# A change to a kernel

A Trainium2 kernel in Tile for eight cores. Each change is traced through the code before it is run; then its result is given, and at the end why.

## The inputs

From the reference program:

~~~python
kernel_name = 'mk_adaln_ffn_d1_seqx_r4_4a0a41'
~~~

The reference program's inputs, by name, type and shape, before any split over the cores:

~~~text
x: bfloat16 [2, 1024, 256]
cond_1024: bfloat16 [2, 256]
L0_cond_Wx: bfloat16 [256, 256]
L0_cond_Wh: bfloat16 [256, 256]
L0_cond_b: bfloat16 [256]
L0_ffn_gate_w: bfloat16 [8, 256]
L0_ffn_wg: bfloat16 [8, 1024, 256]
L0_ffn_wu: bfloat16 [8, 1024, 256]
L0_ffn_wd: bfloat16 [8, 256, 1024]
~~~

## The kernel

This version passes the check below.

~~~python
import concourse.bass as bass
from concourse import mybir
from concourse.libnrt import (
    PhysicalAddress,
    get_dma_mask_from_physical,
    logical_to_physical_core_id,
)
from concourse.masks import make_identity
BF = mybir.dt.bfloat16
FH = mybir.dt.float16
F32 = mybir.dt.float32
ACT = mybir.ActivationFunctionType
OP = mybir.AluOpType
AX = mybir.AxisListType
L = 4
WARM = 18
STEPS = WARM + L
NG = -(-STEPS // L)
HALO = 32
TT = 128
XC = HALO + TT + L
MAX_DEFECT = 2.0 ** -8
CAP = 96
BIG = 256
NARM = 128
def input_shard_spec():
    return {}
class Jobs(list):
    t = None
def _peer(arm, rank):
    base = arm.logical - arm.logical % 8
    phys = logical_to_physical_core_id(base + rank, arm.node_id_4, trn_type="TRN2")
    legal = get_dma_mask_from_physical(int(arm) % 128, phys)
    return PhysicalAddress.from_phys(phys, node_id=arm.node_id_4), legal
def _pick(legal, first, n):
    out, k = 0, 0
    engines = [e for e in range(16) if legal >> e & 1]
    for i in range(n):
        out |= 1 << engines[(first + i) % len(engines)]
    return out
def _die_exchange(tc, cc, sem, done, dst, src):
    for arm in tc.SwitchCoreId([mybir.EngineType.Pool], n=NARM):
        me = arm.logical % 8
        die = me & 4
        tr = []
        for j in range(4):
            pa, legal = _peer(arm, die + j)
            mask = 0xF << (4 * j)
            assert mask & legal == mask
            tr.append(
                bass.RemoteDMATransfer(
                    dma_engine_mask=mask,
                    srcs=[bass.Src(src(j))],
                    dsts=[bass.Dst(dst(me & 3), rid=pa.rid, pnc=pa.pnc, write_sem=sem.sem)],
                )
            )
        cc.remote_dma_fused(tr, local_sem=done)
ROWS = {
    0: [(0, 0, 96, 0)],
    1: [(0, 96, 32, 0), (1, 0, 64, 32)],
    2: [(1, 64, 64, 0), (2, 0, 32, 64)],
    3: [(2, 32, 96, 0)],
}
def _return_rows(tc, cc, sem, done, dst, src, to):
    share = 16 // len(to)
    for arm in tc.SwitchCoreId([mybir.EngineType.Pool], n=NARM):
        me = arm.logical % 8
        die = me & 4
        tr = []
        for n, j in enumerate(to):
            pa, legal = _peer(arm, die + j)
            first = n * share
            for m, (t, p0, rows, q0) in enumerate(ROWS[j]):
                cnt = share if len(ROWS[j]) == 1 else share * (1 if rows == 32 else 3) // 4
                mask = ((1 << cnt) - 1) << first
                first += cnt
                assert mask & legal == mask
                tr.append(
                    bass.RemoteDMATransfer(
                        dma_engine_mask=mask,
                        srcs=[bass.Src(src(t, p0, rows))],
                        dsts=[bass.Dst(dst(me & 3, q0, rows), rid=pa.rid, pnc=pa.pnc, write_sem=sem.sem)],
                    )
                )
        cc.remote_dma_fused(tr, local_sem=done)
def _dense_expert(tc, nc, d, er, hTs, wcol, acc, wn, wT, hidd, pa, wk, identb):
    for kind in range(2):
        nc.sync.dma_start(
            out=wn[kind][:], in_=d[kind][bass.ds(er, 1), :, :].rearrange("o (i p) h -> p (o i) h", p=128)
        )
    nc.sync.dma_start(
        out=wn[2][:], in_=d[2][bass.ds(er, 1), :, :].rearrange("o (t p) i -> p (o t) i", p=128)
    )
    for kind in range(3):
        for q in range(2):
            tpw = pa.tile([128, 1024], BF, name="tpwd", tag="A")
            for n in range(8):
                if kind < 2:
                    src_ = wn[kind][:, n, q * 128 : (q + 1) * 128]
                else:
                    it = q * 4 + n // 2
                    src_ = wn[2][:, n % 2, it * 128 : (it + 1) * 128]
                nc.tensor.transpose(tpw[:, n * 128 : (n + 1) * 128], src_, identb[:])
            nc.vector.tensor_copy(wT[kind][:, 0, q, :], tpw[:])
    wdT = wT[2][:, 0].rearrange("p q (i h) -> p (q i) h", h=256)
    for it in range(8):
        ps_ = []
        for kind in range(2):
            p_ = pa.tile([128, 256], F32, name="GU"[kind] + "d", tag="A")
            for k in range(2):
                nc.tensor.matmul(
                    p_[:], lhsT=wT[kind][:, 0, k, it * 128 : (it + 1) * 128], rhs=hTs[:, k, :],
                    start=(k == 0), stop=(k == 1),
                )
            ps_.append(p_)
        sgd = wk.tile([128, 256], BF, name="sgd")
        nc.scalar.activation(sgd[:], ps_[0][:], ACT.Silu)
        nc.vector.tensor_mul(hidd[:, it, :], ps_[1][:], sgd[:])
    for b in range(2):
        yp = pa.tile([128, 256], F32, name="ypd", tag="A")
        for it in range(8):
            nc.tensor.matmul(
                yp[:], lhsT=hidd[:, it, b * 128 : (b + 1) * 128], rhs=wdT[:, it, :],
                start=(it == 0), stop=(it == 7),
            )
        nc.vector.scalar_tensor_tensor(
            acc[:, b, :], yp[:], wcol(b), acc[:, b, :], op0=OP.mult, op1=OP.add
        )
def _exact(tc, nc, sb, pa, pb, wk, t, x, out, d, wn, wT, hidd):
    Wx, Wh, aug, gwTp, h0x, identb = t
    gwT = sb.tile([128, 2, 8], BF, name="gwTe")
    nc.vector.tensor_copy(
        gwT[:].rearrange("p k (j e) -> p k j e", e=2), gwTp[:].rearrange("p k (e j) -> p k j e", e=2)
    )
    Wh32 = sb.tile([128, 2, 256], F32, name="Wh32")
    nc.vector.tensor_copy(Wh32[:], Wh[:])
    hc = sb.tile([128, 2, 2], F32, name="hc")
    nc.vector.tensor_copy(hc[:], h0x[:, :, 32:34])
    io8 = sb.tile([128, 8], mybir.dt.int32, name="io8")
    nc.gpsimd.iota(io8[:], pattern=[[1, 8]], base=0, channel_multiplier=0)
    io8f = sb.tile([128, 8], F32, name="io8f")
    nc.vector.tensor_copy(io8f[:], io8[:])
    orow = sb.tile([1, 256], BF, name="orow")
    nc.vector.memset(orow[:], 1.0)
    xb = sb.tile([128, 2, 256], BF, name="xb")
    xTf = sb.tile([128, 2, 256], BF, name="xTf")
    XW = sb.tile([128, 2, 2, 128], F32, name="XW")
    hTf = sb.tile([128, 2, 2, 128], FH, name="hTf")
    m8f = sb.tile([128, 2, 8], F32, name="m8f")
    lsf = sb.tile([128, 2, 8], F32, name="lsf")
    ix = sb.tile([128, 2, 8], mybir.dt.uint32, name="ix")
    ixf = sb.tile([128, 2, 8], F32, name="ixf")
    pr = sb.tile([128, 2, 3], F32, name="pr")
    cw = sb.tile([128, 2, 8], F32, name="cw")
    one2 = sb.tile([128, 2, 8], F32, name="one2")
    acc = sb.tile([128, 2, 256], F32, name="acc2")
    ob = sb.tile([128, 2, 256], BF, name="ob")
    with tc.For_i(0, 8, 1) as i:
        nc.sync.dma_start(
            out=xb[:], in_=x[:, bass.ds(i * TT, TT), :].rearrange("b p d -> p b d")
        )
        tp = pb.tile([128, 2, 256], BF, name="tpf", tag="B")
        for k in range(2):
            for b in range(2):
                nc.tensor.transpose(
                    tp[:, k, b * TT : (b + 1) * TT], xb[:, b, k * 128 : (k + 1) * 128], identb[:]
                )
        nc.vector.tensor_copy(xTf[:], tp[:])
        for m in range(2):
            ms = slice(m * 128, (m + 1) * 128)
            px = pa.tile([128, 256], F32, name="px", tag="A")
            for k in range(2):
                nc.tensor.matmul(px[:], lhsT=Wx[:, k, ms], rhs=xTf[:, k, :], start=(k == 0), stop=False)
            nc.tensor.matmul(px[:], lhsT=aug[0:1, ms], rhs=orow[:], start=False, stop=True)
            nc.vector.tensor_copy(XW[:, m].rearrange("p b t -> p (b t)"), px[:])
        with tc.For_i(0, TT, 1) as tt:
            pz = pa.tile([128, 2, 2], F32, name="pz", tag="A")
            for m in range(2):
                for k in range(2):
                    nc.tensor.matmul(
                        pz[:, m, :], lhsT=Wh32[:, k, m * 128 : (m + 1) * 128], rhs=hc[:, k, :],
                        start=(m == 0 and k == 0), stop=(k == 1), skip_group_check=True,
                    )
            z = wk.tile([128, 2, 2], F32, name="z")
            nc.vector.tensor_add(z[:, :, :, None], pz[:, :, :, None], XW[:, :, :, bass.ds(tt, 1)])
            nc.scalar.activation(hc[:], z[:], ACT.Tanh)
            nc.vector.tensor_copy(hTf[:, :, :, bass.ds(tt, 1)], hc[:, :, :, None])
        lgf = pb.tile([128, 2, 8], F32, name="lgf", tag="B")
        for b in range(2):
            for k in range(2):
                nc.tensor.matmul(
                    lgf[:, b, :], lhsT=hTf[:, k, b, :], rhs=gwT[:, k, :],
                    start=(b == 0 and k == 0), stop=(k == 1), skip_group_check=True,
                )
        nc.vector.tensor_copy(lsf[:], lgf[:])
        for b in range(2):
            nc.vector.max(m8f[:, b, :], lsf[:, b, :])
            nc.vector.max_index(ix[:, b, :], m8f[:, b, :], lsf[:, b, :])
        nc.vector.tensor_copy(ixf[:], ix[:])
        nc.vector.tensor_sub(pr[:, :, 0], m8f[:, :, 0], m8f[:, :, 1])
        nc.scalar.activation(pr[:, :, 0], pr[:, :, 0], ACT.Tanh, scale=0.5)
        nc.vector.tensor_scalar(pr[:, :, 1], pr[:, :, 0], 0.5, 0.5, op0=OP.mult, op1=OP.add)
        nc.vector.tensor_scalar(pr[:, :, 2], pr[:, :, 0], -0.5, 0.5, op0=OP.mult, op1=OP.add)
        for b in range(2):
            nc.vector.tensor_scalar(
                one2[:, b, :], io8f[:], ixf[:, b, 1:2], pr[:, b, 2:3], op0=OP.is_equal, op1=OP.mult
            )
            nc.vector.tensor_scalar(
                cw[:, b, :], io8f[:], ixf[:, b, 0:1], pr[:, b, 1:2], op0=OP.is_equal, op1=OP.mult
            )
        nc.vector.tensor_add(cw[:], cw[:], one2[:])
        nc.vector.memset(acc[:], 0.0)
        with tc.For_i(0, 8, 1) as e:
            _dense_expert(
                tc, nc, d, e, hTf[:].rearrange("p k b t -> p k (b t)"),
                lambda b: cw[:, b, bass.ds(e, 1)], acc, wn, wT, hidd, pa, wk, identb,
            )
        nc.vector.tensor_add(ob[:], acc[:], xb[:])
        nc.sync.dma_start(
            out=out[:, bass.ds(i * TT, TT), :].rearrange("b p d -> p b d"), in_=ob[:]
        )
def kernel(tc, ins, outs):
    nc = tc.nc
    E = mybir.EngineType
    with (
        tc.sbuf_pool(name="sb", bufs=1) as sb,
        tc.sbuf_pool(name="wk", bufs=3) as wk,
        tc.psum_pool(name="pa", bufs=4) as pa,
        tc.psum_pool(name="pb", bufs=4) as pb,
        tc.manual_schedule(engines={E.PE, E.Activation, E.DVE, E.SP}),
    ):
        _body(tc, nc, ins, outs[0], sb, wk, pa, pb)
def _body(tc, nc, ins, out, sb, wk, pa, pb):
    x, cond = ins["x"], ins["cond_1024"]
    Wx_d, Wh_d, b_d = ins["L0_cond_Wx"], ins["L0_cond_Wh"], ins["L0_cond_b"]
    gw_d, wg_d, wu_d, wd_d = (
        ins["L0_ffn_gate_w"],
        ins["L0_ffn_wg"],
        ins["L0_ffn_wu"],
        ins["L0_ffn_wd"],
    )
    recv = [sb.tile([128, 4, 2, CAP], FH, name=f"recv{e}") for e in range(2)]
    yrecv = [sb.tile([CAP, 4, 256], BF, name=f"yrecv{e}") for e in range(2)]
    obuf = [[sb.tile([128, 2, 256], BF, name=f"obuf{q}{b}") for b in range(2)] for q in range(4)]
    chkb = sb.tile([128, 8, 12], FH, name="chkb")
    xm = sb.tile([128, 2, 256], BF, name="xm")
    xh = sb.tile([HALO, 2, 256], BF, name="xh")
    Wx = sb.tile([128, 2, 256], BF, name="Wx")
    Wh = sb.tile([128, 2, 256], BF, name="Wh")
    aug = sb.tile([128, 256], BF, name="aug")
    dumb = sb.tile([128, 512], BF, name="dumb")
    warm = sb.tile([128, 1], F32, name="warm")
    nc.vector.memset(warm[:], 0.0)
    nc.vector.memset(dumb[:], 0.0)
    nc.vector.memset(aug[:], 0.0)
    nc.scalar.activation(warm[:], warm[:], ACT.Silu)
    pid_s = nc.sync.partition_id()
    nc.sync.dma_start(
        out=xm[:], in_=x[:, bass.ds(pid_s * TT, TT), :].rearrange("b p d -> p b d")
    )
    hoff = nc.sync.snap(((pid_s + 7) & 7) * TT + (TT - HALO))
    nc.sync.dma_start(
        out=xh[:], in_=x[:, bass.ds(hoff, HALO), :].rearrange("b p d -> p b d")
    )
    nc.scalar.dma_start(out=Wx[:], in_=Wx_d.rearrange("(k p) h -> p k h", p=128))
    nc.scalar.dma_start(out=Wh[:], in_=Wh_d.rearrange("(k p) h -> p k h", p=128))
    def warm_pe(n, w=512):
        for i in range(n):
            nc.tensor.matmul(dps[:, 0:w], lhsT=dumb[:, 0:128], rhs=dumb[:, 0:w], start=True, stop=True)
    dps = pb.tile([128, 512], F32, name="dps", tag="B")
    warm_pe(6)
    warm_pe(1, 384)
    identb = sb.tile([128, 128], BF, name="identb")
    make_identity(nc, identb[:])
    nc.gpsimd.dma_start(out=aug[0:1, :], in_=b_d[None, :])
    small = sb.tile([2, 256], BF, name="small")
    nc.gpsimd.dma_start(out=small[:], in_=cond[:, :])
    gw = sb.tile([8, 256], BF, name="gw")
    nc.gpsimd.dma_start(out=gw[:], in_=gw_d[:, :])
    j_s = nc.sync.snap((pid_s & 3) * 2)
    wn = {}
    for e in range(2):
        for kind, d in ((0, wg_d), (1, wu_d)):
            t = sb.tile([128, 8, 256], BF, name=f"wn{kind}{e}")
            nc.sync.dma_start(
                out=t[:],
                in_=d[bass.ds(j_s + e, 1), :, :].rearrange("o (i p) h -> p (o i) h", p=128),
            )
            wn[kind, e] = t
        t = sb.tile([128, 2, 1024], BF, name=f"wn2{e}")
        nc.sync.dma_start(
            out=t[:],
            in_=wd_d[bass.ds(j_s + e, 1), :, :].rearrange("o (t p) i -> p (o t) i", p=128),
        )
        wn[2, e] = t
    cm = sb.tile([128, 2, 8], F32, name="cm")
    nc.vector.memset(cm[:], 0.0)
    nc.vector.memset(cm[:, 0, 1:8], 1.0)
    nc.vector.memset(cm[:, 1, 0:1], 1.0)
    ind = sb.tile([128, 2, XC], BF, name="ind")
    nc.vector.memset(ind[:], 0.0)
    nc.vector.memset(ind[0:1, :, :], 1.0)
    h0x = sb.tile([128, 2, 128], BF, name="h0x")
    nc.gpsimd.memset(h0x[:], 0.0)
    pid_v = nc.vector.partition_id()
    masks = sb.tile([128, 2], F32, name="masks")
    nc.vector.tensor_copy(masks[:], cm[:, :, bass.ds(pid_v, 1)].rearrange("p a b -> p (a b)"))
    nc.vector.tensor_scalar(
        ind[0:1, :, 0:HALO], ind[0:1, :, 0:HALO], masks[0:1, 0:1], None, op0=OP.mult
    )
    nc.vector.tensor_scalar(
        ind[32:34, :, HALO], identb[32:34, 32:34], masks[32:34, 1:2], None, op0=OP.mult
    )
    xT = sb.tile([128, 2, 2, XC], BF, name="xT")
    nc.gpsimd.memset(xT[:, :, :, HALO + TT :], 0.0)
    tri = sb.tile([128, 128], BF, name="tri")
    nc.gpsimd.memset(tri[:], 1.0)
    nc.gpsimd.affine_select(
        out=tri[:], in_=tri[:], pattern=[[1, 128]], compare_op=OP.is_gt, fill=0.0,
        base=0, channel_multiplier=-1,
    )
    nc.gpsimd.affine_select(
        out=tri[:], in_=tri[:], pattern=[[1, 128]], compare_op=OP.not_equal, fill=-float(BIG),
        base=0, channel_multiplier=-1,
    )
    ones = sb.tile([128, 128], BF, name="ones")
    nc.gpsimd.memset(ones[:], 1.0)
    nc.gpsimd.memset(chkb[:], 0.0)
    iota_i = sb.tile([128, CAP, 4], mybir.dt.int32, name="iota_i")
    nc.gpsimd.iota(iota_i[:], pattern=[[1, CAP], [0, 4]], base=-BIG, channel_multiplier=0)
    iota1 = sb.tile([128, CAP, 4], BF, name="iota1")
    nc.gpsimd.tensor_copy(iota1[:], iota_i[:])
    for q in range(4):
        for b in range(2):
            nc.gpsimd.memset(obuf[q][b][:], 0.0)
    for k in range(2):
        tp = pb.tile([128, 2, TT], BF, name="tpx", tag="B")
        for b in range(2):
            nc.tensor.transpose(tp[:, b, :], xm[:, b, k * 128 : (k + 1) * 128], identb[:])
        nc.vector.tensor_copy(xT[:, k, :, HALO : HALO + TT], tp[:])
    tph = pb.tile([128, 2, 2, HALO], BF, name="tph", tag="B")
    for k in range(2):
        for b in range(2):
            nc.tensor.transpose(
                tph[:, k, b, :], xh[:, b, k * 128 : (k + 1) * 128], identb[0:HALO, 0:HALO]
            )
    nc.vector.tensor_scalar(xT[:, :, 0, 0:HALO], tph[:, :, 0, :], masks[:, 0:1], None, op0=OP.mult)
    nc.scalar.activation(xT[:, :, 1, 0:HALO], tph[:, :, 1, :], ACT.Copy, scale=masks[:, 0:1])
    tp0 = pb.tile([128, 2, 2], BF, name="tp0", tag="B")
    for k in range(2):
        nc.tensor.transpose(tp0[:, k, :], small[0:2, k * 128 : (k + 1) * 128], identb[0:2, 0:2])
    nc.vector.tensor_copy(h0x[:, :, 32:34], tp0[:])
    h0m = sb.tile([128, 2, 2], BF, name="h0m")
    nc.vector.tensor_scalar(h0m[:], tp0[:], masks[:, 1:2], None, op0=OP.mult)
    def prefill(g):
        ps = [pa.tile([128, 2, TT], F32, name="ps", tag="A") for b in range(2)]
        w0 = HALO - WARM + L * g
        jobs = []
        for b in range(2):
            for src_ in (0, 1, 2):
                for m in range(2):
                    ms = slice(m * 128, (m + 1) * 128)
                    if src_ < 2:
                        lhsT, rhs = Wx[:, src_, ms], xT[:, src_, b, w0 : w0 + TT]
                    else:
                        lhsT, rhs = aug[:, ms], ind[:, b, w0 : w0 + TT]
                    def job(o=ps[b][:, m, :], lhsT=lhsT, rhs=rhs, first=(src_ == 0 and m == 0)):
                        nc.tensor.matmul(o, lhsT=lhsT, rhs=rhs, start=first, stop=False, skip_group_check=True)
                    jobs.append(job)
        return ps, jobs
    X0 = HALO - WARM + 2 * L
    XW = sb.tile([128, 2, 2, TT + L * (NG - 3)], F32, name="XW")
    def input_part():
        jobs = Jobs()
        xw = XW.shape[-1]
        for b in range(2):
            for src_ in (0, 1, 2):
                for m in range(2):
                    def job(b=b, src_=src_, m=m):
                        if src_ == 0 and m == 0:
                            jobs.t = pb.tile([128, 2, xw], F32, name="psx", tag="B")
                        ms = slice(m * 128, (m + 1) * 128)
                        if src_ < 2:
                            lhsT, rhs = Wx[:, src_, ms], xT[:, src_, b, X0 : X0 + xw]
                        else:
                            lhsT, rhs = aug[:, ms], ind[:, b, X0 : X0 + xw]
                        nc.tensor.matmul(
                            jobs.t[:, m, :], lhsT=lhsT, rhs=rhs, start=(src_ == 0 and m == 0),
                            stop=(src_ == 2), skip_group_check=True,
                        )
                        if src_ == 2 and m == 1:
                            nc.vector.tensor_copy(XW[:, b], jobs.t[:])
                    jobs.append(job)
        return jobs
    def bank(b, mark):
        t = pa.tile([128, 2, TT], F32, name="ps", tag="A")
        if mark:
            nc.tensor.matmul(
                t[:].rearrange("p m t -> p (m t)"), lhsT=dumb[:, 0:128], rhs=dumb[:, 0 : 2 * TT],
                start=True, stop=False, skip_group_check=True,
            )
        return t
    def fill(t, g, b):
        o = L * (g - 2)
        nc.vector.tensor_copy(t[:], XW[:, b, :, o : o + TT])
    def prefill0(b, s0, s1):
        t = pa.tile([128, 2, s1 - s0, TT // L], F32, name="ps0", tag="A")
        w0 = HALO - WARM
        for src_ in (0, 1, 2):
            for m in range(2):
                ms = slice(m * 128, (m + 1) * 128)
                if src_ < 2:
                    lhsT, rhs = Wx[:, src_, ms], xT[:, src_, b, w0 : w0 + TT]
                else:
                    lhsT, rhs = aug[:, ms], ind[:, b, w0 : w0 + TT]
                nc.tensor.matmul(
                    t[:, m], lhsT=lhsT,
                    rhs=rhs.rearrange("p (c s) -> p s c", s=L)[:, s0:s1, :],
                    start=(src_ == 0 and m == 0), stop=False, skip_group_check=True,
                )
        if s0 <= WARM % L < s1:
            for m in range(2):
                for k in range(2):
                    nc.tensor.matmul(
                        t[:, m, WARM % L - s0, WARM // L : WARM // L + 1],
                        lhsT=Wh[:, k, m * 128 : (m + 1) * 128],
                        rhs=h0m[:, k, b : b + 1], start=False, stop=False, skip_group_check=True,
                    )
        return [t[:, :, s, :] for s in range(s1 - s0)]
    def step_of(t, s):
        return t.rearrange("p m (c s) -> p m c s", s=L)[:, :, :, s]
    tpg = pb.tile([128, 2, 8], BF, name="tpg", tag="B")
    for k in range(2):
        nc.tensor.transpose(tpg[:, k, :], gw[:, k * 128 : (k + 1) * 128], identb[0:8, 0:8])
    warm_pe(1, 128)
    first = [prefill0(b, 0, 1) for b in range(2)]
    gwT = sb.tile([128, 2, 8], BF, name="gwT")
    nc.vector.tensor_copy(
        gwT[:].rearrange("p k (e j) -> p k e j", e=2), tpg[:].rearrange("p k (j e) -> p k e j", e=2)
    )
    identh = sb.tile([128, 128], FH, name="identh")
    nc.vector.tensor_copy(identh[:], identb[:])
    wT = [sb.tile([128, 2, 2, 1024], BF, name=f"wT{kind}") for kind in range(3)]
    wdT = wT[2][:].rearrange("p e q (i h) -> p e (q i) h", h=256)
    late = []
    def wprep():
        for e in range(2):
            for kind in range(3):
                for q in range(2):
                    tpw = pb.tile([128, 1024], BF, name="tpw", tag="B")
                    for n in range(8):
                        if kind < 2:
                            src_ = wn[kind, e][:, n, q * 128 : (q + 1) * 128]
                        else:
                            it = q * 4 + n // 2
                            src_ = wn[2, e][:, n % 2, it * 128 : (it + 1) * 128]
                        nc.tensor.transpose(tpw[:, n * 128 : (n + 1) * 128], src_, identb[:])
                        if n == 7 and (e, kind, q) == (1, 2, 1):
                            late.append(lambda: nc.scalar.copy(wT[2][:, 1, 1, :], tpw[:]))
                        elif n == 7:
                            nc.vector.tensor_copy(wT[kind][:, e, q, :], tpw[:])
                        yield
    wp = wprep()
    def state_rows():
        aps = pb.tile([128, 256], F32, name="aps", tag="B")
        for k in range(2):
            nc.tensor.matmul(aps[:], lhsT=h0x[:, k, :], rhs=Wh[:, k, :], start=(k == 0), stop=(k == 1))
        nc.vector.tensor_copy(aug[32:34, :], aps[32:34, :])
    hT = [sb.tile([128, 2, TT], FH, name=f"hT{b}") for b in range(2)]
    hw = [sb.tile([128, 2, 32], FH, name=f"hw{b}") for b in range(2)]
    hs = [None, None]
    later = []
    lg = [None, None]
    def route(b):
        lg[b] = pb.tile([128, 8], F32, name=f"lg{b}", tag="B")
        for k in range(2):
            nc.tensor.matmul(
                lg[b][:], lhsT=hT[b][:, k, :], rhs=gwT[:, k, :], start=(k == 0), stop=(k == 1),
            )
        for k in range(2):
            nc.tensor.transpose(th[:, b, k * 128 : (k + 1) * 128], hT[b][:, k, :], identh[:])
    for n in range(STEPS):
        g, s = divmod(n, L)
        if n == 1:
            nxt, jobs = prefill(1)
            jobs = iter(jobs + input_part())
        for b in range(2):
            pv = first[b][s] if g == 0 else step_of(ps[b][:], s)
            if n > 0:
                for m in range(2):
                    for k in range(2):
                        nc.tensor.matmul(
                            pv[:, m, :], lhsT=Wh[:, k, m * 128 : (m + 1) * 128],
                            rhs=hs[b][:, k, :], start=False, stop=(k == 1),
                            skip_group_check=True,
                        )
            if n == WARM - 1:
                hs[b] = hw[b][:]
            elif n < WARM:
                ht = wk.tile([128, 2, 32], FH, name=f"ht{b}")
                hs[b] = ht[:]
            else:
                hs[b] = step_of(hT[b][:], n - WARM)
            nc.scalar.activation(hs[b], pv, ACT.Tanh)
            half = 2 * n + b
            if n == STEPS - 1:
                if b == 0:
                    th = pa.tile([128, 2, 256], FH, name="th", tag="A")
                    for _ in range(3):
                        next(wp, None)
                else:
                    route(0)
                    for _ in range(2):
                        next(wp, None)
                    route(1)
                    for _ in wp:
                        pass
                continue
            if half < 3:
                if half != 1:
                    first[half // 2] += prefill0(half // 2, 1, L)
                else:
                    state_rows()
                continue
            if half == 3:
                warm_pe(1, 256)
                continue
            if n == 4:
                later.append(bank(b, True))
            if n < 6:
                for _ in range((4, 4, 1, 3)[n - 2]):
                    next(jobs)()
                continue
            for _ in range(3):
                next(wp, None)
        if n == 6:
            nxt = later
            for b in range(2):
                fill(nxt[b], 2, b)
        elif 1 < g < NG - 1 and s == 0:
            nxt = [bank(b, False) for b in range(2)]
            for b in range(2):
                fill(nxt[b], g + 1, b)
        if s == L - 1:
            ps = nxt
    m8 = sb.tile([128, 2, 8], F32, name="m8")
    sel = sb.tile([128, 2, 8], BF, name="sel")
    for b in range(2):
        nc.vector.max(m8[:, b, :], lg[b][:])
        nc.vector.tensor_tensor(
            sel[:, b, :], lg[b][:], m8[:, b, 1:2].to_broadcast([128, 8]), op=OP.is_ge
        )
    dl = sb.tile([128, 2], F32, name="dl")
    nc.gpsimd.tensor_sub(dl[:], m8[:, :, 0], m8[:, :, 1])
    def warm_in(t, n, w):
        for _ in range(n):
            nc.tensor.matmul(t[:, 0:w], lhsT=dumb[:, 0:128], rhs=dumb[:, 0:w], start=True, stop=True)
    cnt0 = pb.tile([128, 8], F32, name="cnt0", tag="B")
    nc.tensor.matmul(cnt0[:], lhsT=tri[:], rhs=sel[:, 0, :], start=True, stop=True)
    ct = pa.tile([128, 2, 8], F32, name="ct", tag="A")
    cnt, tot = [cnt0[:], ct[:, 0, :]], ct[:, 1, :]
    for n, (lhsT, b) in enumerate(((ones, 0), (tri, 1), (ones, 0), (ones, 1))):
        nc.tensor.matmul(
            ct[:, n // 2, :], lhsT=lhsT[:], rhs=sel[:, b, :], start=(n == 0), stop=(n % 2 == 1),
            skip_group_check=True,
        )
    htok = sb.tile([128, 2, 256], FH, name="htok")
    for b in range(2):
        nc.scalar.copy(htok[:, b, :], th[:, b, :])
    th1 = sb.tile([128, 2], F32, name="th1")
    nc.scalar.activation(th1[:], dl[:], ACT.Tanh, scale=0.5)
    cnt16 = sb.tile([128, 2, 8], BF, name="cnt16")
    P = [sb.tile([128, 2, CAP, 4], BF, name=f"P{par}") for par in range(2)]
    disp = [sb.tile([128, 4, 2, CAP], FH, name=f"disp{par}") for par in range(2)]
    def spread(t, par, b):
        return t[:, b, None, 4 * par : 4 * par + 4].to_broadcast([128, CAP, 4])
    def one_hot(par, b):
        nc.vector.tensor_tensor(P[par][:, b], iota1[:], spread(cnt16, par, b), op=OP.is_equal)
    def dispatch(par, warm):
        dps_ = [pa.tile([128, CAP, 4], F32, name="dp", tag="A") for k in range(2)]
        warm_in(dps_[0][:].rearrange("p s j -> p (s j)"), warm, 4 * CAP)
        for b in range(2):
            for k in range(2):
                nc.tensor.matmul(
                    dps_[k][:].rearrange("p s j -> p (s j)"),
                    lhsT=htok[:, b, k * 128 : (k + 1) * 128],
                    rhs=P[par][:, b].rearrange("p s j -> p (s j)"),
                    start=(b == 0), stop=(b == 1),
                )
        return dps_
    def evacuate(par, dps_):
        for k, copy in ((0, nc.vector.tensor_copy), (1, nc.scalar.copy)):
            copy(disp[par][:, :, k, :], dps_[k][:].rearrange("p s j -> p j s"))
    is1 = sb.tile([128, 2, 8], F32, name="is1")
    w2 = sb.tile([128, 2], F32, name="w2")
    wt = sb.tile([128, 2, 8], F32, name="wt")
    wtb = sb.tile([128, 2, 8], BF, name="wtb")
    def is_first(b):
        nc.vector.tensor_tensor(
            is1[:, b, :], lg[b][:], m8[:, b, 0:1].to_broadcast([128, 8]), op=OP.is_ge
        )
    nc.vector.tensor_copy(cnt16[:, 0, :], cnt[0])
    is_first(0)
    one_hot(0, 0)
    nc.vector.tensor_copy(cnt16[:, 1, :], cnt[1])
    is_first(1)
    one_hot(0, 1)
    nc.gpsimd.tensor_scalar(w2[:], th1[:], -0.5, 0.5, op0=OP.mult, op1=OP.add)
    nc.gpsimd.tensor_tensor(wt[:], sel[:], w2[:, :, None].to_broadcast([128, 2, 8]), op=OP.mult)
    nc.gpsimd.tensor_tensor(is1[:], is1[:], th1[:, :, None].to_broadcast([128, 2, 8]), op=OP.mult)
    nc.gpsimd.tensor_tensor(wt[:], wt[:], is1[:], op=OP.add)
    nc.gpsimd.tensor_copy(wtb[:], wt[:])
    over = sb.tile([1, 16], mybir.dt.int32, name="over")
    nc.vector.tensor_scalar(
        over[:, 0:8].rearrange("p (j e) -> p e j", e=2), tot[0:1, :].rearrange("p (e j) -> p e j", e=2),
        float(CAP), None, op0=OP.is_gt,
    )
    nc.vector.tensor_reduce(over[:, 8:9], over[:, 0:8], axis=AX.X, op=OP.max)
    one_hot(1, 0)
    one_hot(1, 1)
    dp0 = dispatch(0, 2)
    evacuate(0, dp0)
    Pw = [sb.tile([128, 2, CAP, 4], BF, name=f"Pw{par}") for par in range(2)]
    PT = [sb.tile([CAP, 4, 2, TT], BF, name=f"PT{par}") for par in range(2)]
    def combine_weights(par, b):
        nc.vector.tensor_tensor(Pw[par][:, b], P[par][:, b], spread(wtb, par, b), op=OP.mult)
    def combine_matrix(par):
        for h in range(2):
            tpp = pb.tile([CAP, 2, 2, TT], BF, name="tpp", tag="B")
            for j in range(2):
                for b in range(2):
                    nc.tensor.transpose(tpp[:, j, b, :], Pw[par][:, b, :, 2 * h + j], identb[:])
            if h == 0:
                nc.scalar.copy(PT[par][:, 0:2], tpp[:])
            else:
                nc.vector.tensor_copy(PT[par][:, 2:4], tpp[:])
    combine_weights(0, 0)
    combine_weights(0, 1)
    xr = sb.tile([128, 2, 256], F32, name="xr")
    nc.gpsimd.tensor_copy(xr[:], xm[:])
    dW = (wg_d, wu_d, wd_d)
    wnd = [sb.tile([128, 8, 256], BF, name="wnd0"), sb.tile([128, 8, 256], BF, name="wnd1"),
           sb.tile([128, 2, 1024], BF, name="wnd2")]
    wTd = [sb.tile([128, 1, 2, 1024], BF, name=f"wTd{kind}") for kind in range(3)]
    hidd = sb.tile([128, 8, 256], BF, name="hidd")
    any_over = nc.values_load(over[0:1, 8:9], min_val=0, max_val=1)
    with tc.If(any_over > 0):
        wl = sb.tile([128, 2, 8], F32, name="wl")
        for b in range(2):
            nc.vector.scalar_tensor_tensor(
                wl[:, b, :], cnt16[:, b, :], float(CAP - BIG), wt[:, b, :], op0=OP.is_ge, op1=OP.mult
            )
        by_e = lambda t: t.rearrange("p (e j) -> p j e", e=2)
        wle = sb.tile([128, 2, 4, 2], F32, name="wle")
        for b in range(2):
            nc.vector.tensor_copy(wle[:, b], by_e(wl[:, b, :]))
        hTc = sb.tile([128, 2, 2 * TT], FH, name="hTc")
        for b in range(2):
            nc.vector.tensor_copy(hTc[:, :, b * TT : (b + 1) * TT], hT[b][:])
        with tc.For_i(0, 8, 1) as eo:
            this = nc.values_load(over[0:1, bass.ds(eo, 1)], min_val=0, max_val=1)
            with tc.If(this > 0):
                _dense_expert(
                    tc, nc, dW, eo, hTc[:],
                    lambda b: wle[:, b].rearrange("p j e -> p (j e)")[:, bass.ds(eo, 1)],
                    xr, wnd, wTd, hidd, pa, wk, identb,
                )
    dp1 = dispatch(1, 0)
    evacuate(1, dp1)
    late[0]()
    combine_matrix(0)
    groups = [list(range(8))]
    with tc.collective(
        replica_groups=groups,
        shared_outs=[t[:] for t in recv + yrecv + sum(obuf, []) + [chkb]],
        sems=14,
    ) as cc:
        s_d0, s_d1, s_y0, s_y1, s_c, s_done, *s_o = cc.sems
        for par, s_d in ((0, s_d0), (1, s_d1)):
            _die_exchange(
                tc, cc, s_d, s_done,
                lambda r, par=par: recv[par][:, r].rearrange("p k s -> p (k s)"),
                lambda j, par=par: disp[par][:, j].rearrange("p k s -> p (k s)"),
            )
        N = 4 * CAP
        hid = [sb.tile([128, 8, N], BF, name=f"hid{e}") for e in range(2)]
        def gate_up(e, it):
            G = pa.tile([128, N], F32, name="G", tag="A")
            U = pa.tile([128, N], F32, name="U", tag="A")
            for kind, ps_ in ((0, G), (1, U)):
                for k in range(2):
                    nc.tensor.matmul(
                        ps_[:], lhsT=wT[kind][:, e, k, it * 128 : (it + 1) * 128],
                        rhs=recv[e][:, :, k, :], start=(k == 0), stop=(k == 1),
                    )
            sg = wk.tile([128, N], BF, name="sg")
            nc.scalar.activation(sg[:], G[:], ACT.Silu)
            nc.vector.tensor_mul(hid[e][:, it, :], U[:], sg[:])
        def down(e, t):
            yp = pb.tile([128, 256], F32, name="yp", tag="B")
            for it in range(8):
                nc.tensor.matmul(
                    yp[:], lhsT=hid[e][:, it, t * 128 : (t + 1) * 128], rhs=wdT[:, e, it, :],
                    start=(it == 0), stop=(it == 7),
                )
            nc.scalar.copy(ysend[e][:, t, :], yp[:])
        def give_back(e, sem, to):
            _return_rows(
                tc, cc, sem, s_done,
                lambda r, q0, rows, e=e: yrecv[e][q0 : q0 + rows, r, :],
                lambda t, p0, rows, e=e: ysend[e][p0 : p0 + rows, t, :],
                to=to,
            )
        ysend = [sb.tile([128, 3, 256], BF, name=f"ysend{e}") for e in range(2)]
        dd = sb.tile([128, 2, 2, 31], F32, name="dd")
        chk = sb.tile([128, 12], FH, name="chk")
        last = [step_of(hT[b][:], L - 1) for b in range(2)]
        def check(n):
            if n == 0:
                for b in range(2):
                    nc.gpsimd.tensor_sub(dd[:, :, b, :], hw[b][:, :, 1:], last[b][:, :, 0:31])
                nc.vector.tensor_tensor(chk[:, 1:3], m8[:, :, 1], m8[:, :, 2], op=OP.is_equal)
            elif n == 1:
                nc.vector.tensor_reduce(
                    chk[:, 0:1], dd[:], axis=AX.XYZ, op=OP.max, apply_absolute_value=True
                )
                nc.gpsimd.memset(chk[:, 3:4], 0.0)
            elif n == 2:
                for b in range(2):
                    nc.gpsimd.tensor_copy(chk[:, 4 + 2 * b : 6 + 2 * b], hw[b][:, :, 0])
                    nc.gpsimd.tensor_copy(chk[:, 8 + 2 * b : 10 + 2 * b], last[b][:, :, 31])
            else:
                for arm in tc.SwitchCoreId([mybir.EngineType.Pool], n=NARM):
                    me = arm.logical % 8
                    pa0, legal = _peer(arm, 0)
                    tr = [
                        bass.RemoteDMATransfer(
                            dma_engine_mask=_pick(legal, 0, 4),
                            srcs=[bass.Src(chk[:])],
                            dsts=[bass.Dst(chkb[:, me], rid=pa0.rid, pnc=pa0.pnc, write_sem=s_c.sem)],
                        )
                    ]
                    cc.remote_dma_fused(tr, local_sem=s_done)
                    if me == 0:
                        cc.wait_inc(s_c, 32, acquire=[chkb[:]])
        bd = sb.tile([128, 7, 4], F32, name="bd")
        fl = sb.tile([128, 2], F32, name="fl")
        okb = sb.tile([128, 1], BF, name="okb")
        bad = sb.tile([1, 1], mybir.dt.int32, name="bad")
        def verdict(n):
            if n == 0:
                nc.gpsimd.tensor_sub(bd[:], chkb[:, 1:8, 4:8], chkb[:, 0:7, 8:12])
                nc.vector.tensor_reduce(
                    fl[:, 0:1], bd[:], axis=AX.XY, op=OP.max, apply_absolute_value=True
                )
            elif n == 1:
                nc.vector.tensor_reduce(fl[:, 1:2], chkb[:, :, 0:3], axis=AX.XY, op=OP.max)
            elif n == 2:
                nc.vector.tensor_max(fl[:, 0:1], fl[:, 0:1], fl[:, 1:2])
                nc.vector.tensor_scalar(okb[:], fl[:, 0:1], MAX_DEFECT, None, op0=OP.is_le)
            else:
                okn = pb.tile([1, 1], F32, name="okn", tag="B")
                nc.tensor.matmul(okn[:], lhsT=okb[:], rhs=ones[:, 0:1], start=True, stop=True)
                nc.vector.tensor_scalar(bad[:], okn[:], 127.5, None, op0=OP.is_lt)
        cc.wait_inc(s_d0, 16, acquire=[recv[0][:]])
        for it in range(8):
            gate_up(0, it)
            if it >= 4:
                check(it - 4)
            if it in (2, 3):
                combine_weights(1, it - 2)
        cc.wait_inc(s_d1, 16, acquire=[recv[1][:]])
        gate_up(1, 0)
        down(0, 0)
        down(0, 1)
        for it in range(1, 8):
            gate_up(1, it)
            if 3 <= it < 6:
                verdict(it - 3)
        down(0, 2)
        verdict(3)
        give_back(0, s_y0, range(4))
        down(1, 0)
        down(1, 1)
        give_back(1, s_y1, (0, 1))
        down(1, 2)
        give_back(1, s_y1, (2, 3))
        combine_matrix(1)
        ops = [pb.tile([128, 256], F32, name="op_", tag="B") for b in range(2)]
        cc.wait_inc(s_y0, 16, acquire=[yrecv[0][:]])
        for e in range(2):
            if e == 1:
                cc.wait_inc(s_y1, 32, acquire=[yrecv[1][:]])
            for b in range(2):
                for j in range(4):
                    nc.tensor.matmul(
                        ops[b][:], lhsT=PT[e][:, j, b, :], rhs=yrecv[e][:, j, :],
                        start=(e == 0 and j == 0), stop=(e == 1 and j == 3),
                    )
        osend = [sb.tile([128, 256], BF, name=f"osend{b}") for b in range(2)]
        for b in range(2):
            nc.vector.tensor_add(osend[b][:], ops[b][:], xr[:, b, :])
        for b in range(2):
            for arm in tc.SwitchCoreId([mybir.EngineType.Pool], n=NARM):
                me = arm.logical % 8
                pa0, legal = _peer(arm, 0)
                q = me // 2
                tr = [
                    bass.RemoteDMATransfer(
                        dma_engine_mask=_pick(legal, 0, 8),
                        srcs=[bass.Src(osend[b][:])],
                        dsts=[bass.Dst(obuf[q][b][:, me % 2], rid=pa0.rid, pnc=pa0.pnc, write_sem=s_o[2 * q + b].sem)],
                    )
                ]
                cc.remote_dma_fused(tr, local_sem=s_done)
                if me == 0:
                    for q in (0, 2, 1, 3):
                        cc.wait_inc(s_o[2 * q + b], 16, acquire=[obuf[q][b][:]])
        cc.wait_inc(
            s_done, 5 * 16 + 4 + 2 * 8,
            acquire_for_writing=[t[:] for t in disp + ysend + osend + [chk]],
            block_collective=True,
        )
    for q in (0, 2, 1, 3):
        for b in range(2):
            eng = nc.sync if b == 0 else nc.scalar
            eng.dma_start(
                out=out[b, q * 256 : (q + 1) * 256, :].rearrange("(r p) d -> p r d", p=128),
                in_=obuf[q][b][:],
            )
    is_bad = nc.values_load(bad[0:1, 0:1], min_val=0, max_val=1)
    with tc.If(is_bad > 0):
        _exact(
            tc, nc, sb, pa, pb, wk, (Wx, Wh, aug, gwT, h0x, identb), x, out, dW, wnd, wTd, hidd
        )
~~~

## The check

Each version is built for the chip and then run in the instruction-level simulator with its race detector on. The run must end, and the outputs must be finite and agree with the reference within bounds. A version can fail by a data race, a semaphore race, a deadlock, NaN or inf, wrong values, a read of memory that it has not written, or a refusal by the build. The simulator fills memory that was never written with NaN and refuses most reads of bytes that still belong to an earlier tile. Tile gives a tile its slot at its first write; tiles of one tag take their slots in the order in which the code first writes them, while other ready work may be reordered; a deadlock over slots is found when the kernel is built. The race detector takes semaphore waits and drains, with what follows from them, as order. Queue order serves between TensorE's matmuls and transposes, except in the row-tile case below; on another engine it does not order a compute instruction's write after an earlier compute instruction's read, whatever the distance. It also counts as data races, when nothing orders them, two engines on one PSUM bank and 32-partition quadrant, reads included; two matmuls from different row tiles of one tiling mode into one bank and quadrant; and two Pool instructions in which different Q7 cores both read or both write the same 16 partitions, the cores being counted from each operand's start partition. A wait on an engine's compute instruction covers its earlier compute instructions. Most reads of SBUF or PSUM bytes last written under another tensor's name are refused, padding included.

## Change 1, to the kernel above

~~~diff
--- before.py
+++ after.py
@@ -55,12 +55,14 @@
                 )
             )
         cc.remote_dma_fused(tr, local_sem=done)
-ROWS = {
-    0: [(0, 0, 96, 0)],
-    1: [(0, 96, 32, 0), (1, 0, 64, 32)],
-    2: [(1, 64, 64, 0), (2, 0, 32, 64)],
-    3: [(2, 32, 96, 0)],
-}
+def _pieces(j, r):
+    out, n = [], 0
+    while n < CAP:
+        a, b = divmod(CAP * j + n, 128), divmod(CAP * r + n, 128)
+        rows = min(CAP - n, 128 - a[1], 128 - b[1])
+        out.append((a, b, rows))
+        n += rows
+    return out
 def _return_rows(tc, cc, sem, done, dst, src, to):
     share = 16 // len(to)
     for arm in tc.SwitchCoreId([mybir.EngineType.Pool], n=NARM):
@@ -70,16 +72,18 @@
         for n, j in enumerate(to):
             pa, legal = _peer(arm, die + j)
             first = n * share
-            for m, (t, p0, rows, q0) in enumerate(ROWS[j]):
-                cnt = share if len(ROWS[j]) == 1 else share * (1 if rows == 32 else 3) // 4
+            pieces = _pieces(j, me & 3)
+            for m, (a, b, rows) in enumerate(pieces):
+                cnt = share * rows // CAP if m < len(pieces) - 1 else (n + 1) * share - first
+                cnt = max(cnt, 1)
                 mask = ((1 << cnt) - 1) << first
                 first += cnt
                 assert mask & legal == mask
                 tr.append(
                     bass.RemoteDMATransfer(
                         dma_engine_mask=mask,
-                        srcs=[bass.Src(src(t, p0, rows))],
-                        dsts=[bass.Dst(dst(me & 3, q0, rows), rid=pa.rid, pnc=pa.pnc, write_sem=sem.sem)],
+                        srcs=[bass.Src(src(*a, rows))],
+                        dsts=[bass.Dst(dst(*b, rows), rid=pa.rid, pnc=pa.pnc, write_sem=sem.sem)],
                     )
                 )
         cc.remote_dma_fused(tr, local_sem=done)
@@ -240,7 +244,7 @@
         ins["L0_ffn_wd"],
     )
     recv = [sb.tile([128, 4, 2, CAP], FH, name=f"recv{e}") for e in range(2)]
-    yrecv = [sb.tile([CAP, 4, 256], BF, name=f"yrecv{e}") for e in range(2)]
+    yrecv = [sb.tile([128, 3, 256], BF, name=f"yrecv{e}") for e in range(2)]
     obuf = [[sb.tile([128, 2, 256], BF, name=f"obuf{q}{b}") for b in range(2)] for q in range(4)]
     chkb = sb.tile([128, 8, 12], FH, name="chkb")
     xm = sb.tile([128, 2, 256], BF, name="xm")
@@ -326,9 +330,9 @@
     ones = sb.tile([128, 128], BF, name="ones")
     nc.gpsimd.memset(ones[:], 1.0)
     nc.gpsimd.memset(chkb[:], 0.0)
-    iota_i = sb.tile([128, CAP, 4], mybir.dt.int32, name="iota_i")
-    nc.gpsimd.iota(iota_i[:], pattern=[[1, CAP], [0, 4]], base=-BIG, channel_multiplier=0)
-    iota1 = sb.tile([128, CAP, 4], BF, name="iota1")
+    iota_i = sb.tile([128, 4, CAP], mybir.dt.int32, name="iota_i")
+    nc.gpsimd.iota(iota_i[:], pattern=[[0, 4], [1, CAP]], base=-BIG, channel_multiplier=0)
+    iota1 = sb.tile([128, 4, CAP], BF, name="iota1")
     nc.gpsimd.tensor_copy(iota1[:], iota_i[:])
     for q in range(4):
         for b in range(2):
@@ -356,9 +360,9 @@
         ps = [pa.tile([128, 2, TT], F32, name="ps", tag="A") for b in range(2)]
         w0 = HALO - WARM + L * g
         jobs = []
-        for b in range(2):
-            for src_ in (0, 1, 2):
-                for m in range(2):
+        for srcs in ((0, 1), (2,)):
+            for b, src_, m in ((b, src_, m) for b in range(2) for src_ in srcs for m in range(2)):
+                if True:
                     ms = slice(m * 128, (m + 1) * 128)
                     if src_ < 2:
                         lhsT, rhs = Wx[:, src_, ms], xT[:, src_, b, w0 : w0 + TT]
@@ -456,7 +460,12 @@
                             src_ = wn[2, e][:, n % 2, it * 128 : (it + 1) * 128]
                         nc.tensor.transpose(tpw[:, n * 128 : (n + 1) * 128], src_, identb[:])
                         if n == 7 and (e, kind, q) == (1, 2, 1):
-                            late.append(lambda: nc.scalar.copy(wT[2][:, 1, 1, :], tpw[:]))
+                            late.extend([
+                                lambda h=h: nc.scalar.copy(
+                                    wT[2][:, 1, 1, h * 256 : (h + 1) * 256], tpw[:, h * 256 : (h + 1) * 256]
+                                )
+                                for h in range(4)
+                            ])
                         elif n == 7:
                             nc.vector.tensor_copy(wT[kind][:, e, q, :], tpw[:])
                         yield
@@ -519,11 +528,9 @@
             if half < 3:
                 if half != 1:
                     first[half // 2] += prefill0(half // 2, 1, L)
-                else:
-                    state_rows()
                 continue
             if half == 3:
-                warm_pe(1, 256)
+                state_rows()
                 continue
             if n == 4:
                 later.append(bank(b, True))
@@ -569,47 +576,49 @@
         nc.scalar.copy(htok[:, b, :], th[:, b, :])
     th1 = sb.tile([128, 2], F32, name="th1")
     nc.scalar.activation(th1[:], dl[:], ACT.Tanh, scale=0.5)
-    cnt16 = sb.tile([128, 2, 8], BF, name="cnt16")
-    P = [sb.tile([128, 2, CAP, 4], BF, name=f"P{par}") for par in range(2)]
+    cnt16 = sb.tile([128, 2, 8, 2], BF, name="cnt16")
+    P = [sb.tile([128, 2, 4, CAP], BF, name=f"P{par}") for par in range(2)]
     disp = [sb.tile([128, 4, 2, CAP], FH, name=f"disp{par}") for par in range(2)]
     def spread(t, par, b):
-        return t[:, b, None, 4 * par : 4 * par + 4].to_broadcast([128, CAP, 4])
+        return t[:, b, 4 * par : 4 * par + 4, None, :].to_broadcast([128, 4, CAP // 2, 2])
+    def pairs(t):
+        return t.rearrange("p j (s two) -> p j s two", two=2)
     def one_hot(par, b):
-        nc.vector.tensor_tensor(P[par][:, b], iota1[:], spread(cnt16, par, b), op=OP.is_equal)
+        nc.vector.tensor_tensor(pairs(P[par][:, b]), pairs(iota1[:]), spread(cnt16, par, b), op=OP.is_equal)
     def dispatch(par, warm):
-        dps_ = [pa.tile([128, CAP, 4], F32, name="dp", tag="A") for k in range(2)]
-        warm_in(dps_[0][:].rearrange("p s j -> p (s j)"), warm, 4 * CAP)
+        dps_ = [pa.tile([128, 4, CAP], F32, name="dp", tag="A") for k in range(2)]
+        warm_in(dps_[0][:].rearrange("p j s -> p (j s)"), warm, 4 * CAP)
         for b in range(2):
             for k in range(2):
                 nc.tensor.matmul(
-                    dps_[k][:].rearrange("p s j -> p (s j)"),
+                    dps_[k][:].rearrange("p j s -> p (j s)"),
                     lhsT=htok[:, b, k * 128 : (k + 1) * 128],
-                    rhs=P[par][:, b].rearrange("p s j -> p (s j)"),
+                    rhs=P[par][:, b].rearrange("p j s -> p (j s)"),
                     start=(b == 0), stop=(b == 1),
                 )
         return dps_
     def evacuate(par, dps_):
         for k, copy in ((0, nc.vector.tensor_copy), (1, nc.scalar.copy)):
-            copy(disp[par][:, :, k, :], dps_[k][:].rearrange("p s j -> p j s"))
+            copy(disp[par][:, :, k, :], dps_[k][:])
     is1 = sb.tile([128, 2, 8], F32, name="is1")
     w2 = sb.tile([128, 2], F32, name="w2")
     wt = sb.tile([128, 2, 8], F32, name="wt")
-    wtb = sb.tile([128, 2, 8], BF, name="wtb")
+    wtb = sb.tile([128, 2, 8, 2], BF, name="wtb")
     def is_first(b):
         nc.vector.tensor_tensor(
             is1[:, b, :], lg[b][:], m8[:, b, 0:1].to_broadcast([128, 8]), op=OP.is_ge
         )
-    nc.vector.tensor_copy(cnt16[:, 0, :], cnt[0])
+    nc.vector.tensor_copy(cnt16[:, 0], cnt[0][:, :, None].to_broadcast([128, 8, 2]))
     is_first(0)
     one_hot(0, 0)
-    nc.vector.tensor_copy(cnt16[:, 1, :], cnt[1])
+    nc.vector.tensor_copy(cnt16[:, 1], cnt[1][:, :, None].to_broadcast([128, 8, 2]))
     is_first(1)
     one_hot(0, 1)
     nc.gpsimd.tensor_scalar(w2[:], th1[:], -0.5, 0.5, op0=OP.mult, op1=OP.add)
     nc.gpsimd.tensor_tensor(wt[:], sel[:], w2[:, :, None].to_broadcast([128, 2, 8]), op=OP.mult)
     nc.gpsimd.tensor_tensor(is1[:], is1[:], th1[:, :, None].to_broadcast([128, 2, 8]), op=OP.mult)
     nc.gpsimd.tensor_tensor(wt[:], wt[:], is1[:], op=OP.add)
-    nc.gpsimd.tensor_copy(wtb[:], wt[:])
+    nc.gpsimd.tensor_copy(wtb[:], wt[:, :, :, None].to_broadcast([128, 2, 8, 2]))
     over = sb.tile([1, 16], mybir.dt.int32, name="over")
     nc.vector.tensor_scalar(
         over[:, 0:8].rearrange("p (j e) -> p e j", e=2), tot[0:1, :].rearrange("p (e j) -> p e j", e=2),
@@ -620,20 +629,24 @@
     one_hot(1, 1)
     dp0 = dispatch(0, 2)
     evacuate(0, dp0)
-    Pw = [sb.tile([128, 2, CAP, 4], BF, name=f"Pw{par}") for par in range(2)]
-    PT = [sb.tile([CAP, 4, 2, TT], BF, name=f"PT{par}") for par in range(2)]
+    Pw = [sb.tile([128, 2, 4, CAP], BF, name=f"Pw{par}") for par in range(2)]
+    PT = [sb.tile([128, 2, 3, TT], BF, name=f"PT{par}") for par in range(2)]
     def combine_weights(par, b):
-        nc.vector.tensor_tensor(Pw[par][:, b], P[par][:, b], spread(wtb, par, b), op=OP.mult)
+        nc.vector.tensor_tensor(
+            pairs(Pw[par][:, b]), pairs(P[par][:, b]), spread(wtb, par, b), op=OP.mult
+        )
     def combine_matrix(par):
-        for h in range(2):
-            tpp = pb.tile([CAP, 2, 2, TT], BF, name="tpp", tag="B")
-            for j in range(2):
-                for b in range(2):
-                    nc.tensor.transpose(tpp[:, j, b, :], Pw[par][:, b, :, 2 * h + j], identb[:])
-            if h == 0:
-                nc.scalar.copy(PT[par][:, 0:2], tpp[:])
-            else:
-                nc.vector.tensor_copy(PT[par][:, 2:4], tpp[:])
+        tpps = []
+        for b in range(2):
+            tpp = pb.tile([128, 3, TT], BF, name="tpp", tag="B")
+            for t in range(3):
+                nc.tensor.transpose(
+                    tpp[:, t, :],
+                    Pw[par][:, b].rearrange("p j s -> p (j s)")[:, 128 * t : 128 * t + 128],
+                    identb[:],
+                )
+            tpps.append(tpp)
+        return tpps
     combine_weights(0, 0)
     combine_weights(0, 1)
     xr = sb.tile([128, 2, 256], F32, name="xr")
@@ -648,7 +661,7 @@
         wl = sb.tile([128, 2, 8], F32, name="wl")
         for b in range(2):
             nc.vector.scalar_tensor_tensor(
-                wl[:, b, :], cnt16[:, b, :], float(CAP - BIG), wt[:, b, :], op0=OP.is_ge, op1=OP.mult
+                wl[:, b, :], cnt16[:, b, :, 0], float(CAP - BIG), wt[:, b, :], op0=OP.is_ge, op1=OP.mult
             )
         by_e = lambda t: t.rearrange("p (e j) -> p j e", e=2)
         wle = sb.tile([128, 2, 4, 2], F32, name="wle")
@@ -667,8 +680,7 @@
                 )
     dp1 = dispatch(1, 0)
     evacuate(1, dp1)
-    late[0]()
-    combine_matrix(0)
+    tpp0 = combine_matrix(0)
     groups = [list(range(8))]
     with tc.collective(
         replica_groups=groups,
@@ -707,7 +719,7 @@
         def give_back(e, sem, to):
             _return_rows(
                 tc, cc, sem, s_done,
-                lambda r, q0, rows, e=e: yrecv[e][q0 : q0 + rows, r, :],
+                lambda t, p0, rows, e=e: yrecv[e][p0 : p0 + rows, t, :],
                 lambda t, p0, rows, e=e: ysend[e][p0 : p0 + rows, t, :],
                 to=to,
             )
@@ -767,8 +779,15 @@
             gate_up(0, it)
             if it >= 4:
                 check(it - 4)
-            if it in (2, 3):
+            if it == 1:
+                nc.scalar.copy(PT[0][:, 0], tpp0[0][:])
+            elif it in (2, 3):
                 combine_weights(1, it - 2)
+                late[it - 2]()
+            elif it in (4, 5):
+                late[it - 2]()
+            elif it == 6:
+                nc.vector.tensor_copy(PT[0][:, 1], tpp0[1][:])
         cc.wait_inc(s_d1, 16, acquire=[recv[1][:]])
         gate_up(1, 0)
         down(0, 0)
@@ -785,17 +804,19 @@
         give_back(1, s_y1, (0, 1))
         down(1, 2)
         give_back(1, s_y1, (2, 3))
-        combine_matrix(1)
+        tpp1 = combine_matrix(1)
+        nc.scalar.copy(PT[1][:, 0], tpp1[0][:])
+        nc.vector.tensor_copy(PT[1][:, 1], tpp1[1][:])
         ops = [pb.tile([128, 256], F32, name="op_", tag="B") for b in range(2)]
         cc.wait_inc(s_y0, 16, acquire=[yrecv[0][:]])
         for e in range(2):
             if e == 1:
                 cc.wait_inc(s_y1, 32, acquire=[yrecv[1][:]])
             for b in range(2):
-                for j in range(4):
+                for t in range(3):
                     nc.tensor.matmul(
-                        ops[b][:], lhsT=PT[e][:, j, b, :], rhs=yrecv[e][:, j, :],
-                        start=(e == 0 and j == 0), stop=(e == 1 and j == 3),
+                        ops[b][:], lhsT=PT[e][:, b, t, :], rhs=yrecv[e][:, t, :],
+                        start=(e == 0 and t == 0), stop=(e == 1 and t == 2),
                     )
         osend = [sb.tile([128, 256], BF, name=f"osend{b}") for b in range(2)]
         for b in range(2):
~~~

### Trace

1. Hunks in order.
   - `ROWS` becomes `_pieces(j, r)`: rows cut at 128 on both the sender's and the receiver's side.
   - `_return_rows`: new masks per piece, sems `s_y0`/`s_y1`, `s_done`.
   - `yrecv[e]`: `[CAP, 4, 256]` to `[128, 3, 256]`.
   - `iota_i`, `iota1`: `[128, 4, CAP]`.
   - `prefill`: bias jobs (`src_` 2) after all the x jobs; pool tag A.
   - `late`: four quarter copies of the last `tpw` (tag B).
   - `state_rows()` moves from half 1 to half 3, and `warm_pe(1, 256)` goes.
   - `cnt16`, `wtb` gain a trailing 2; `P`, `Pw` become j-major; `spread`, `pairs`, `dispatch`, `evacuate` follow.
   - `PT` is `[128, 2, 3, TT]`; `combine_matrix` returns two B tiles. Overflow branch reads `cnt16[:, b, :, 0]`.
   - `tpp0` and `late` copies move into the `gate_up(0, it)` loop; the final matmuls run over `t` in 3.

2. `_pieces` by hand. (j=0, r=0): one piece, 96 rows. (0,1): destination row 96 is (0,96), 32 rows; then source (0,32), destination (1,0), 64. (1,2): source (0,96), destination (1,64), 32; source (1,0), destination (1,96), 32; source (1,32), destination (2,0), 32. (2,3): source (1,64), destination (2,32), 64; then (2,0) to (2,96), 32. (3,3): (2,32) to (2,32), 96. Each covers 96 rows and none crosses row 128 on either side. A receiver gets rows 96r..96r+95 from r = 0..3, so all 384 rows of `[128, 3]` are written once. No remote write overlaps another.

3. Masks. With `share` 4: [96] takes 4; [32,64] takes `4*32//96` = 1 then 3; [64,32] takes 2, 2; [32,32,32] takes 1, 1, 2. With `share` 8: [32,64] takes 2, 6; [64,32] takes 5, 3; three pieces take 2, 2, 4. The last count `(n + 1) * share - first` always fills the share, and pieces in a share use disjoint bits. Per receiver, `s_y0` gets 4 senders × 4 = 16, and `s_y1` gets 4 × 8 = 32, matching `wait_inc(s_y0, 16` and `wait_inc(s_y1, 32`. The union is 16 engines per call, so `5 * 16 + 4 + 2 * 8` for `s_done` still holds.

4. Can 64 rows run on 5 engines, or 32 on 3? The splitting inside `remote_dma_fused` is not printed. The kernel before the change already put 64 rows on 3 and on 6 engines, neither of which divides 64, so an even split is not required by what is shown. A call now carries up to 9 transfers (r=1: 2+2+3+2) against 6. A limit there is not visible; this remains a small open risk.

5. Does an early return read unwritten `ysend` rows? `give_back(1, s_y1, (0, 1))` runs before `down(1, 2)`. For j = 0, 1 source rows are 0..191, so t is 0 or 1 with last row (1,63). `down(1, 0)` and `down(1, 1)` wrote those.

6. `state_rows` at half 3. It writes `aug[32:34, :]`, which `prefill0` and `prefill` read against `ind[32:34, :, HALO]`. `prefill0(b, 0, 1)` covers positions 14, 18, ..., so not 32. `prefill0(0, 1, L)` at half 0 and `prefill0(1, 1, L)` at half 2 cover 32 (s = 2, c = 4) and add `Wh` times `h0m` explicitly. Before, the half 2 call came after `state_rows` and got the initial state twice for b = 1, in chain 4. Now both see the zeros of `nc.vector.memset(aug[:], 0.0)`, so it is added once. This is more accurate than before, not less.

7. Do the group 1 jobs now read `aug` before its new value? Jobs start at n = 2, half 4, after half 3 in program order, so Tile orders them after the DVE copy. Job counts: 2×4 + 2×4 + 2×1 + 2×3 = 24 = 12 + 12. The first 8 are x jobs for both b, the next 4 are bias jobs at n = 3, b = 0; group 1 starts at n = 4. `input_part` follows, its `aug` reads later still. The `start` flag is on `src_ == 0 and m == 0`, first in each of the two banks; m = 1 then finds clear bits and overwrites, and the bias adds. The default arguments fix `o`, `lhsT`, `rhs` per job. Sound.

8. One-hot layout. `iota1[p, j, s]` = s − 256. `spread` gives `[128, 4, 1, 2]` broadcast to `[128, 4, 48, 2]`: three free dims, and the Trainium skill, on DVE scalar operands, describes the two-tensor layout as three 3-D patterns, with the partitions apart from them (SBUF page). Both halves of each pair in `cnt16` hold the same count, written by `cnt[0][:, :, None].to_broadcast([128, 8, 2])` from one PSUM input. Values −256..−161 are exact in bf16. `wtb` is filled the same way by Pool, SBUF to SBUF.

9. Dispatch: `dps_` is `[128, 4, 96]` fp32, 1536 bytes, one bank. `evacuate` copies shape `[128, 4, 96]` to `disp[par][:, :, k, :]`, also `[128, 4, 96]`. The order j, s matches `recv`. `cnt16[:, b, :, 0]` is `[128, 8]` with step 2, legal for the overflow branch.

10. Combine. Column 128t + p of `Pw` is slot j·96 + s, as is row p of block t in `yrecv`. The transposes are 128×128 bf16 into 3 × 128 contiguous columns, 768 bytes, one bank, even lengths. `PT[par][:, b]` is `[128, 3, TT]`, equal to `tpp`. The sum has 2 × 3 matmuls per b; `start` at (0,0), `stop` at (1,2). Each b has its own bank.

11. B slots (4). The twelfth `tpw` is first written before `lg0`; the generator's 96 yields are spent as 90 + 3 + 2 + the rest. Then `lg0`, `lg1`, `cnt0` fill the pool. `tpp0[0]` and `tpp0[1]` are first written while that `tpw` is still live, as its copies now follow `gate_up(0, 2)` to `(0, 5)`. Would they need its slot? A strict rotation would give `tpp0[0]` the `tpw` slot and lock: the transposes precede `gate_up` on PE, and the copies need those Silus on ACT first. But `dps` in the earlier code lives across `tpx`, `tpx`, `tph`, `tp0` while still used by a later `warm_pe`; a rotation would lock there. Slots therefore come from a free pool, and `lg0`, `lg1`, `cnt0` end at `is_first` and the `cnt16` copies, earlier in the program. One slot remains.

12. Later B tiles: `tpp0[0]` is read at it = 1, `tpw` at it = 2..5, `tpp0[1]` at it = 6; `yp` first appears after the loop. At the end `tpp1` ×2 and `ops` ×2 make four, and the `yp` and `okn` tiles have been read by earlier copies. No cycle.

13. Late copies: `late[it - 2]` for it 2..5 gives indices 0..3, `h` bound by default, `tpw` the last one. They cover columns 0..1023 of `wT[2][:, 1, 1, :]`, first read by `down(1, 0)`. `PT[0][:, 0]` and `[:, 1]` are written before the `ops` matmuls. The ACT and DVE readers of `tpp` tiles use different banks, and Tile orders each behind PE.

14. Space: `yrecv` and `PT` shrink from 2048 to 1536 bytes each; the small tiles grow by tens of bytes.

15. Weighing. No fault followed from any step. The riskiest new access is the three-piece remote write into `yrecv`, closed by the row cover of step 2 and the 16 and 32 counts of step 3. The slot held by `tpw` is the second, closed by the `dps` lifetime. What stays open is the unseen engine split of step 4. The forecast is a pass.

Verdict before the run: it passes the check (chance of passing: 83 in 100).

### Result

The version passed the check.

## Why change 1 passed

A near version was refused by the build:

~~~text
AssertionError: matmul: the stationary operand (lhsT) lowers to [[768, 128], [1, 4], [4, 32]], which must be a [K, M] pattern with exactly one free dimension (got 3 dims including the partition dim); slice or rearrange lhsT so its free dims merge (the compiler back end: "RHS AP can only have one free dimension")
~~~

From that version to this one (the hunks that bear on the fault; 7 others are left out):

~~~diff
--- before.py
+++ after.py
@@ -56,4 +56,12 @@
             )
         cc.remote_dma_fused(tr, local_sem=done)
+def _pieces(j, r):
+    out, n = [], 0
+    while n < CAP:
+        a, b = divmod(CAP * j + n, 128), divmod(CAP * r + n, 128)
+        rows = min(CAP - n, 128 - a[1], 128 - b[1])
+        out.append((a, b, rows))
+        n += rows
+    return out
 def _return_rows(tc, cc, sem, done, dst, src, to):
     share = 16 // len(to)
@@ -618,8 +630,10 @@
     dp0 = dispatch(0, 2)
     evacuate(0, dp0)
-    Pw = [sb.tile([128, 2, CAP, 4], BF, name=f"Pw{par}") for par in range(2)]
+    Pw = [sb.tile([128, 2, 4, CAP], BF, name=f"Pw{par}") for par in range(2)]
     PT = [sb.tile([128, 2, 3, TT], BF, name=f"PT{par}") for par in range(2)]
     def combine_weights(par, b):
-        nc.vector.tensor_tensor(Pw[par][:, b], P[par][:, b], spread(wtb, par, b), op=OP.mult)
+        nc.vector.tensor_tensor(
+            pairs(Pw[par][:, b]), pairs(P[par][:, b]), spread(wtb, par, b), op=OP.mult
+        )
     def combine_matrix(par):
         tpps = []
@@ -629,5 +643,5 @@
                 nc.tensor.transpose(
                     tpp[:, t, :],
-                    Pw[par][:, b, 32 * t : 32 * t + 32, :].rearrange("p s j -> p j s"),
+                    Pw[par][:, b].rearrange("p j s -> p (j s)")[:, 128 * t : 128 * t + 128],
                     identb[:],
                 )
@@ -706,6 +720,6 @@
             _return_rows(
                 tc, cc, sem, s_done,
-                lambda r, m, e=e: yrecv[e][32 * r : 32 * r + 32, m, :],
-                lambda n, e=e: ysend[e][n % 4 * 32 : n % 4 * 32 + 32, n // 4, :],
+                lambda t, p0, rows, e=e: yrecv[e][p0 : p0 + rows, t, :],
+                lambda t, p0, rows, e=e: ysend[e][p0 : p0 + rows, t, :],
                 to=to,
             )
~~~

The easiest place to break is the operand of the transposes in `combine_matrix`. They reach TensorE as the stationary operand, and the message states the deciding rule: a [K, M] pattern with exactly one free dimension. The builder enforces it and cites the compiler back end.

In the near version `Pw` was `[128, 2, CAP, 4]`, and the operand was `Pw[par][:, b, 32 * t : 32 * t + 32, :].rearrange("p s j -> p j s")`. The row is 2·96·4 = 768 elements; j steps 1 for 4, s steps 4 for 32. That is the printed `[[768, 128], [1, 4], [4, 32]]`: the outer step 1 is not 32·4, so the two dims cannot merge.

Now `Pw` is `[128, 2, 4, CAP]`. The flattened `"p j s -> p (j s)"` cut at `128 * t : 128 * t + 128` has step 1 and count 128, one free dim. The kernel before the change used `Pw[par][:, b, :, 2 * h + j]`, step 4 and count 96, also one.

The price is a new slot order, j·96 + s, in which blocks of 128 straddle senders. `_pieces` cuts the returned rows at both 128 boundaries, so `yrecv` follows the order of `PT`; each receiver gets rows 96r to 96r + 95 from four senders, 384 in all.

On a chip. No chip run of this version is shown, and a pass in the simulator leaves that open.

The trace in hindsight. The forecast was right. Step 10 came nearest: it placed column 128t + p at slot j·96 + s and sized the output, but never tested the transposed input against the one-free-dimension rule; step 15 ranked the remote write first instead. Steps 2 and 3 close the row cover and the counts 16 and 32.

Step 4 rested on the unprinted splitting inside `remote_dma_fused`; the pass settles, for the simulator, that nine transfers in a call and 64 rows on 5 engines are accepted. Step 11 inferred a free pool from the life of `dps`; the build found no deadlock, as it predicted.

To carry over. When a change feeds TensorE a rearranged slice as its stationary operand, write out the steps and counts of its free dims and check that they merge into one. If the layout is altered to make them merge, follow the new slot order to every producer and consumer.
